# A change to a kernel

A Trainium2 kernel in Tile for eight cores. Each change is traced through the code before it is run; then its result is given, and at the end why.

## The inputs

From the reference program:

~~~python
kernel_name = 'mk_adj_ffn_d2_adj_r2_eb4aef'
~~~

The reference program's inputs, by name, type and shape, before any split over the cores:

~~~text
x: bfloat16 [8192, 128]
adj: bfloat16 [8192, 8192]
L0_gnn_W: bfloat16 [128, 128]
L0_ffn_gate_w: bfloat16 [128, 8]
L0_ffn_gate_b: bfloat16 [8]
L0_ffn_W1: bfloat16 [8, 128, 256]
L0_ffn_b1: bfloat16 [8, 256]
L0_ffn_W2: bfloat16 [8, 256, 128]
L0_ffn_b2: bfloat16 [8, 128]
L1_gnn_weight: bfloat16 [256, 128]
L1_gnn_bias: bfloat16 [128]
L1_ffn_Wg: bfloat16 [128, 8]
L1_ffn_bg: bfloat16 [8]
L1_ffn_W1: bfloat16 [8, 128, 256]
L1_ffn_b1: bfloat16 [8, 256]
L1_ffn_W2: bfloat16 [8, 256, 128]
L1_ffn_b2: bfloat16 [8, 128]
~~~

## The kernel

This version passes the check below. Lines that stand in the diff are not repeated here, as marked.

~~~python
import concourse.bass as bass
import concourse.tile as tile
from concourse import mybir
BF = mybir.dt.bfloat16
F32 = mybir.dt.float32
ALU = mybir.AluOpType
ACTF = mybir.ActivationFunctionType
ET = mybir.EngineType
AXX = mybir.AxisListType.X
GROUPS = [list(range(8))]
P = 128
# ... lines 12 to 18 stand in the diff
def kernel(tc, ins, outs):
    nc = tc.nc
    x, adj, out = ins["x"], ins["adj"], outs[0]
    PE, DVE, ACT, POOL = nc.tensor, nc.vector, nc.scalar, nc.gpsimd
    with (
        tc.sbuf_pool(name="const", bufs=1) as cp,
        tc.sbuf_pool(name="keep", bufs=1) as kp,
        tc.psum_pool(name="acc", bufs=1) as accp,
        tc.psum_pool(name="ph", bufs=3) as php,
        tc.psum_pool(name="py", bufs=2) as pyp,
        tc.psum_pool(name="misc", bufs=1) as mp,
        tc.sbuf_pool(name="small", bufs=2) as sp,
        tc.manual_schedule(engines={ET.PE, ET.DVE, ET.Activation, ET.Pool, ET.SP}),
    ):
        adjT = kp.tile([P, NT, 32, P], F32, name="adjT")
        adjv = adjT[:].bitcast(BF).rearrange("p t b (m q) -> p t b m q", q=2)
        xown = kp.tile([P, NT, P], BF, name="xown")
        xcur = kp.tile([P, NT, P], F32, name="xcur")
        xs = kp.tile([P, NR, NT, P], BF, name="xs")
        yall = xs
        ymine = kp.tile([P, NT, P], BF, name="ymine")
        dis = kp.tile([P, NT], F32, name="dis")
        oall = adjT[:, 0, :, :].bitcast(BF).rearrange("p b m -> p (b m)").rearrange(
            "p (r i d) -> p r i d", r=NR, i=NT)
        omine = ymine
        r0 = nc.sync.partition_id() * 1024
        nc.sync.dma_start(out=xown[:].rearrange("p (g q) d -> p g (q d)", q=2),
                          in_=x[bass.ds(r0, 1024), :].rearrange("(g p q) d -> p g (q d)", p=P, q=2))
        idf = cp.tile([P, P], F32, name="idf")
        idb = cp.tile([P, P], BF, name="idb")
        POOL.memset(idf[:], 0.0)
        POOL.affine_select(out=idf[:], in_=idf[:], compare_op=ALU.not_equal, fill=1.0,
                           base=0, pattern=[[-1, P]], channel_multiplier=1)
        mhalf = cp.tile([P, 8], F32, name="mhalf")
        POOL.memset(mhalf[:], -0.5)
        onec = cp.tile([P, 1], BF, name="onec")
        DVE.memset(onec[:], 1.0)
        ones1 = cp.tile([1, P], BF, name="ones1")
        DVE.memset(ones1[:], 1.0)
        def rstd(dst, var):
            n = var.shape[1]
            POOL.tensor_scalar(dst, var, EPS, None, ALU.add)
            POOL.tensor_tensor(dst, dst, mhalf[:, 0:n], ALU.pow)
        def ln_tile(mv, i, src):
            bn_one(mv, i, src)()
        def bn_one(mv, i, src):
            st = sp.tile([P, 6], F32, name="bnst", bufs=4)
            DVE.bn_stats(st[:], src)
            return lambda: DVE.bn_aggr(mv[:, i, :], st[:])
        def ln_pair(mv, i, srcs):
            for f in [bn_one(mv, i + n, srcs[n]) for n in range(2)]:
                f()
            rstd(mv[:, i:i + 2, 1], mv[:, i:i + 2, 1])
        w0T = cp.tile([P, P], BF, name="w0T")
        w1g = cp.tile([P, 2, P], BF, name="w1g")
        biasg = cp.tile([1, P], BF, name="biasg")
        W1_0 = cp.tile([P, 8, 256], BF, name="W1_0")
        W2_0 = cp.tile([P, 8, 256], BF, name="W2_0")
        wv = xs[:, :, 0:4, :].rearrange("p g j d -> p g (j d)")
        W1 = [W1_0[:], wv[:, :, 0:256]]
        W2 = [W2_0[:], wv[:, :, 256:512]]
        GW = [cp.tile([P, 8], F32, name=f"GW_{l}") for l in range(2)]
        GB = [cp.tile([P, 8], F32, name=f"GB_{l}") for l in range(2)]
        B1 = [cp.tile([P, 16], F32, name=f"B1_{l}") for l in range(2)]
        B2 = [cp.tile([8, P], BF, name=f"B2_{l}") for l in range(2)]
        zrow = cp.tile([1, 512], BF, name="zrow")
        names = [("L0_ffn_gate_w", "L0_ffn_gate_b", "L0_ffn_W1", "L0_ffn_b1", "L0_ffn_W2", "L0_ffn_b2"),
                 ("L1_ffn_Wg", "L1_ffn_bg", "L1_ffn_W1", "L1_ffn_b1", "L1_ffn_W2", "L1_ffn_b2")]
        raww = cp.tile([P, P], BF, name="raww")
        rawg = [cp.tile([P, 8], BF, name=f"rawg{l}") for l in range(2)]
        rawgb = [cp.tile([1, 8], BF, name=f"rawgb{l}") for l in range(2)]
        rawb = [cp.tile([16, P], BF, name=f"rawb{l}") for l in range(2)]
        dn = cp.tile([P, NT], F32, name="dn")
        cwd = nc.dram_tensor("cw_rows", [2, 2, 8, 512], BF)
        def small_loads():
            yield raww[:], ins["L0_gnn_W"][:, :]
            yield w1g[:], ins["L1_gnn_weight"].rearrange("(t p) f -> p t f", p=P)
            yield biasg[:], ins["L1_gnn_bias"].rearrange("(o f) -> o f", o=1)
            for l in range(2):
                g, gb, a, b, c, d = names[l]
                yield rawg[l][:], ins[g][:, :]
                yield rawgb[l][:], ins[gb].rearrange("(o f) -> o f", o=1)
                yield rawb[l][:], ins[b].rearrange("e (t p) -> (e t) p", p=P)
                yield B2[l][:], ins[d][:, :]
        smalls = small_loads()
        def load_small(n):
            for _ in range(n):
                nxt = next(smalls, None)
                if nxt is not None:
                    nc.sync.dma_start(out=nxt[0], in_=nxt[1])
        def prep_small():
            pw = php.tile([P, P], BF, name="pw", tag="ph")
            PE.transpose(pw[:, 0:P], raww[:], idb[:])
            ACT.copy(w0T[:], pw[:, 0:P])
            yield
            for l in range(2):
                POOL.tensor_copy(GW[l][:], rawg[l][:])
                pg = php.tile([P, 8], F32, name="pg", tag="ph")
                PE.matmul(pg[:], lhsT=ones1[:], rhs=rawgb[l][:], start=True, stop=True)
                ACT.copy(GB[l][:], pg[:])
                yield
                pb = php.tile([P, 16], BF, name="pb", tag="ph")
                PE.transpose(pb[:, 0:16], rawb[l][:], idb[0:16, 0:16])
                ACT.copy(B1[l][:], pb[:, 0:16])
                yield
        def load_weights(l, q):
            q.dma_start(out=W1[l], in_=ins[names[l][2]].rearrange("e d h -> d e h"))
            for t in range(2):
                q.dma_start(out=W2[l][:, :, t * P:(t + 1) * P],
                                  in_=ins[names[l][4]].rearrange("e (t p) d -> t p e d", p=P)[t])
        acc = accp.tile([P, 2, 512], F32, name="acc0", tag="acc")
        with (
            tc.sbuf_pool(name="stage", bufs=4) as stp,
# ... lines 132 to 138 stand in the diff
            def load(t):
                for u in range(4):
                    st = stp.tile([P, 2048], BF, name="st")
                    nc.sync.dma_start(out=st[:], in_=adjr[t, u])
                    stages[t, u] = st
            def flip(t, u):
                st = stages.pop((t, u))
                DVE.transpose(adjT[:, t, :, 32 * u:32 * u + 32],
                              st[:].bitcast(F32).rearrange("p (r b k) -> p b r k", r=2, k=16))
                ACT.activation(junk[:], st[:].rearrange("p (r f) -> p r f", r=2)[:, :, 0:AB * 32],
                               ACTF.Copy, accum_out=rsA[:, t, u:u + 1])
            def slots(s):
                t, u0, nu = STAGES[s]
# ... lines 152 to 163 stand in the diff
                    PE.matmul(pw[:], lhsT=idb[:], rhs=adjv[:, 0, 0:4, :, 0], start=True, stop=True)
                    cols -= 512
            def old_new(s):
                t, u0, nu = STAGES[s]
                c0, w = 32 * u0, 32 * nu
                def piece(b, q, xsl):
                    def f():
                        PE.matmul(acc[:, t // 4, (t % 4) * P + c0:(t % 4) * P + c0 + w], lhsT=xsl,
                                  rhs=adjv[:, t, b, c0:c0 + w, q], start=False, stop=False)
# ... lines 173 to 202 stand in the diff
            load(1)
            DVE.memset(zrow[:], 0.0)
            for h in range(2):
                PE.matmul(acc[:, h, :], lhsT=zrow[:, 0:P], rhs=zrow[:], start=True, stop=False)
            warm = sp.tile([P, 1], F32, name="warm")
            ACT.activation(warm[:], mhalf[:, 0:1], ACTF.Gelu)
            mv0 = sp.tile([P, NT, 2], F32, name="mv0")
            for h in range(2):
                for f in [bn_one(mv0, i, xown[:, i, :]) for i in range(4 * h, 4 * h + 4)]:
                    f()
                rstd(mv0[:, 4 * h:4 * h + 4, 1], mv0[:, 4 * h:4 * h + 4, 1])
            flip(0, 0)
            for i in range(NT):
                DVE.tensor_scalar(ymine[:, i, :], xown[:, i, :], mv0[:, i, 0:1], mv0[:, i, 1:2],
                                  ALU.subtract, ALU.mult)
            incx = cc.remote_dma_broadcast_einops(xs[:], ymine[:], remote_sem=sems[-1],
                                                  repeat="R (g k) t d -> S (R k) g t d", sizes={"g": 8})
            flip(0, 1)
            selw = cp.tile([P, 32], F32, name="selw")
            DVE.tensor_reduce(selw[:], idf[:].rearrange("p (a m) -> p m a", a=4), AXX, ALU.add)
            gsel = cp.tile([P, 8], F32, name="gsel")
            DVE.tensor_reduce(gsel[:].rearrange("p (u q) -> p u q", q=2),
                              idf[:].rearrange("p (u k q) -> p u q k", u=4, q=2), AXX, ALU.add)
            ksel = cp.tile([P, 16], F32, name="ksel")
# ... lines 227 to 233 stand in the diff
                pd = pds[s] = php.tile([P, 1], F32, name="pd", tag="ph")
                for b in range(AB, 32):
                    for q in range(2):
                        PE.matmul(pd[a:z], lhsT=adjv[:, t, b, a:z, q], rhs=onec[:],
                                  start=(b == AB and q == 0), stop=False)
                for u in range(u0, u0 + nu):
                    PE.matmul(pd[32 * u:32 * u + 32], lhsT=selw[:], rhs=rsA[:, t, u:u + 1],
                              start=False, stop=True, tile_position=(0, 32 * u))
                old_new(s)
                summed.add(s)
            def ev_deg(s):
                t, u0, nu = STAGES[s]
                a, z = 32 * u0, 32 * (u0 + nu)
# ... lines 247 to 280 stand in the diff
                pdis = pyp.tile([P, 2], F32, name="pdis", tag="py")
                for q in range(2):
                    PE.matmul(pdis[h0:h0 + 64, q:q + 1],
                              lhsT=idf[:].rearrange("p (k q) -> p q k", q=2)[:, q, :], rhs=dn[:, t:t + 1],
                              start=True, stop=True)
                ACT.copy(dis[h0:h0 + 64, 2 * (t // 2):2 * (t // 2) + 2], pdis[h0:h0 + 64, :])
            prep = prep_small()
            order = [(t, u) for t in range(NT) for u in range(4)]
            end = {s: 4 * t + u0 + nu - 1 for s, (t, u0, nu) in enumerate(STAGES)}
            LS = len(STAGES) - 1
            for n, (t, u) in enumerate(order):
                if u == 0:
                    if t + 2 < NT:
                        load(t + 2)
                    if t:
# ... lines 296 to 323 stand in the diff
            tc.sbuf_pool(name="cwb", bufs=4) as cbp,
            tc.sbuf_pool(name="work", bufs=2) as wk,
        ):
            class Half:
                pass
            def unpermute(half, a):
                aggT = wk.tile([P, 512], BF, name="aggT")
# ... lines 331 to 367 stand in the diff
                S.pl = mp.tile([P, 4, 8], F32, name="pl", tag="misc")
                for i in range(4):
                    PE.matmul(S.pl[:, i, :], lhsT=S.xf4[:, i, :], rhs=GW[l][:], start=True, stop=True)
            def route(l, S):
                lg = sp.tile([P, 4, 8], F32, name="lg")
                top = sp.tile([P, 4, 8], F32, name="top")
                cw = S.cw = sp.tile([P, 4, 8], F32, name="cw")
                out = [lambda: DVE.tensor_tensor(lg[:], S.pl[:], GB[l][:].unsqueeze(1).broadcast_to([P, 4, 8]), ALU.add)]
                def tops():
                    for i in range(4):
                        DVE.max(top[:, i, :], lg[:, i, :])
                out.append(tops)
                if l == 0:
                    sh = sp.tile([P, 4, 8], F32, name="sh")
                    th = sp.tile([P, 4, 8], F32, name="th")
                    ex = sp.tile([P, 4, 8], F32, name="ex")
                    m = sp.tile([P, 4, 8], F32, name="m")
                    ssum = sp.tile([P, 4], F32, name="ssum")
                    rsum = sp.tile([P, 4], F32, name="rsum")
                    def a1():
                        DVE.tensor_tensor(sh[:], lg[:], bc(top[:, :, 0]), ALU.subtract)
                        ACT.activation(th[:], sh[:], ACTF.Tanh, scale=0.5)
                    out += [
                        a1,
                        lambda: DVE.tensor_tensor(m[:], lg[:], bc(top[:, :, 1]), ALU.is_ge),
                        lambda: DVE.tensor_scalar(sh[:], th[:], -1.0, 1.0, ALU.mult, ALU.add),
                        lambda: DVE.reciprocal(sh[:], sh[:]),
                        lambda: DVE.scalar_tensor_tensor(ex[:], th[:], 1.0, sh[:], ALU.add, ALU.mult),
                        lambda: DVE.tensor_reduce(ssum[:], ex[:], AXX, ALU.add),
                        lambda: DVE.tensor_tensor(m[:], m[:], ex[:], ALU.mult),
                        lambda: DVE.reciprocal(rsum[:], ssum[:]),
                        lambda: DVE.tensor_tensor(cw[:], m[:], bc(rsum[:]), ALU.mult),
                    ]
                else:
                    out.append(lambda: DVE.tensor_tensor(cw[:], lg[:], bc(top[:, :, 1]), ALU.is_ge))
                return out
            def rows(l, S):
                pc = mp.tile([8, 512], F32, name="pc", tag="misc")
                for i in range(4):
                    PE.transpose(pc[:, i * P:(i + 1) * P], S.cw[:, i, :], idf[:])
                S.cwT = sp.tile([8, 512], BF, name="cwT")
                DVE.tensor_copy(S.cwT[:], pc[:])
                dr = cwd[l, S.half]
                nc.sync.dma_start(out=dr, in_=S.cwT[:])
                if S.half == 0:
                    for e in range(0, 8, 2):
                        fetch(l, S, e)
            def fetch(l, S, e):
# ... lines 416 to 514 stand in the diff
                for g in range(8):
                    for j in range(4 * kh, 4 * kh + 4):
                        PE.matmul(acc1[:, h, :], lhsT=yall[:, g, j, :],
                                  rhs=adjv[:, 4 * h:4 * h + 4, 8 * (j // 2) + g, :, j % 2],
                                  start=(kh == 0 and g == 0 and j == 0),
                                  stop=(kh == 1 and g == 7 and j == 7))
                        yield
            for _ in gnn1(0, 0):
                pass
            for half in range(2):
                pt = mp.tile([P, 512], BF, name="pty", tag="misc")
                for i in range(4):
                    PE.transpose(pt[:, i * P:(i + 1) * P], ymine[:, half * 4 + i, :], idb[:])
                yTk = xown[:, 4 * half:4 * half + 4, :].rearrange("p i d -> p (i d)")
                ACT.copy(yTk, pt[:])
                y1T.append(yTk)
            for _ in gnn1(0, 1):
                pass
            load_weights(1, nc.sync)
            for _ in gnn1(1, 0):
                pass
            ccm = tc.collective(replica_groups=GROUPS, shared_outs=[adjT[:, 0, :, :]], sems=2)
            cc = ccm.__enter__()
            sems = cc.sems
            ov = out.rearrange("(r g p q) d -> g p r (q d)", r=NR, g=4, q=2)
            def project(half):
                aggT = unpermute(half, acc1)
                po = pyp.tile([P, 4, P], F32, name="po", tag="py")
                for i in range(4):
                    PE.matmul(po[:, i, :], lhsT=y1T[half][:, i * P:(i + 1) * P], rhs=w1g[:, 0, :], start=True, stop=False)
                    PE.matmul(po[:, i, :], lhsT=ones1[:], rhs=biasg[:], start=False, stop=False)
                    PE.matmul(po[:, i, :], lhsT=aggT[:, i * P:(i + 1) * P], rhs=w1g[:, 1, :], start=False, stop=True)
# ... lines 547 to 580 stand in the diff
~~~

## The check

Each version is built for the chip and then run in the instruction-level simulator with its race detector on. The run must end, and the outputs must be finite and agree with the reference within bounds. A version can fail by a data race, a semaphore race, a deadlock, NaN or inf, wrong values, a read of memory that it has not written, or a refusal by the build. The simulator fills memory that was never written with NaN and refuses most reads of bytes that still belong to an earlier tile. Tile gives a tile its slot at its first write; tiles of one tag take their slots in the order in which the code first writes them, while other ready work may be reordered; a deadlock over slots is found when the kernel is built.

## Change 1, to the kernel above

~~~diff
--- before.py
+++ after.py
@@ -12,7 +12,7 @@
 NT = 8
 NR = 8
 EPS = 1e-5
-AB = 24
+AB = 20
 STAGES = [(t, 0, 4) for t in range(6)] + [(6, 0, 2), (6, 2, 2), (7, 0, 2), (7, 2, 2)]
 def input_shard_spec():
     return {"adj": (("core_a", "core_b", "hbm"), None)}
@@ -132,7 +132,7 @@
             tc.sbuf_pool(name="pha", bufs=1) as pa,
         ):
             junk = pa.tile([P, 2, AB * 32], BF, name="junk")
-            dstat = pa.tile([P, 3, P], F32, name="dstat")
+            colall = pa.tile([P, len(STAGES), 8], F32, name="colall")
             rsA = pa.tile([P, NT, 4], F32, name="rsA")
             adjr = adj.rearrange("(t u m) (a j) -> t u a m j", u=4, m=32, a=4)
             stages = {}
@@ -152,12 +152,16 @@
                 return [(4 * t + u, q, xs[:, 4 * (t % 2) + u, 2 * (t // 2) + q, :])
                         for u in range(u0, u0 + nu) for q in range(2)]
             fill = []
-            def drain(cols, least=0):
+            def drain(cols, least=0, h=None):
                 least = cols - least
-                while fill and cols > 0:
-                    n, f = fill.pop(0)
-                    f()
-                    cols -= n
+                n = 0
+                while n < len(fill) and cols > 0:
+                    if h is None or fill[n][2] == h:
+                        c, f, _ = fill.pop(n)
+                        f()
+                        cols -= c
+                    else:
+                        n += 1
                 if cols > least:
                     pw = php.tile([P, 512], F32, name="pwarm", tag="ph")
                 while cols > least:
@@ -173,30 +177,32 @@
                     return f
                 for j in sorted(scaled):
                     for sl in slots(j):
-                        fill.append((w, piece(*sl)))
+                        fill.append((w, piece(*sl), t // 4))
             scaled, summed = set(), set()
             def new_k(s):
                 t, u0, nu = STAGES[max(summed)]
                 end = 32 * (u0 + nu)
                 full = t + 1 if end == P else t
-                def piece(n, b, q, xsl, last):
+                def piece(h, b, q, xsl, last):
+                    a, z = 4 * h, min(4 * h + 4, full)
+                    part = end if full == t and t // 4 == h else 0
                     def f():
-                        for h in range(2):
-                            a, z = 4 * h, min(4 * h + 4, full)
-                            if z > a:
-                                PE.matmul(acc[:, h, 0:(z - a) * P], lhsT=xsl, rhs=adjv[:, a:z, b, :, q],
-                                          start=False, stop=last)
-                        if full == t:
+                        if z > a:
+                            PE.matmul(acc[:, h, 0:(z - a) * P], lhsT=xsl, rhs=adjv[:, a:z, b, :, q],
+                                      start=False, stop=last)
+                        if part:
                             o = (t % 4) * P
-                            PE.matmul(acc[:, t // 4, o:o + end], lhsT=xsl, rhs=adjv[:, t, b, 0:end, q],
+                            PE.matmul(acc[:, h, o:o + end], lhsT=xsl, rhs=adjv[:, t, b, 0:end, q],
                                       start=False, stop=False)
-                    return f
+                    c = max(z - a, 0) * P + part
+                    if c:
+                        fill.append((c, f, h))
                 sl = slots(s)
                 for n, (b, q, xsl) in enumerate(sl):
-                    fill.append((full * P + (end if full == t else 0),
-                                 piece(n, b, q, xsl, s == len(STAGES) - 1 and n == len(sl) - 1)))
+                    for h in range(2):
+                        piece(h, b, q, xsl, s == len(STAGES) - 1 and n == len(sl) - 1)
                 scaled.add(s)
-            ccm = tc.collective(replica_groups=GROUPS, shared_outs=[dstat[:], xs[:]], sems=len(STAGES) + 1)
+            ccm = tc.collective(replica_groups=GROUPS, shared_outs=[colall[:], xs[:]], sems=len(STAGES) + 1)
             cc = ccm.__enter__()
             sems = cc.sems
             load(0)
@@ -227,7 +233,7 @@
             DVE.tensor_reduce(ksel[:], idf[:].rearrange("p (u k q) -> p k u q", u=4, q=2),
                               mybir.AxisListType.XY, ALU.add)
             DVE.tensor_copy(idb[:], idf[:])
-            pds, pscs, rows, cols = {}, {}, {}, {}
+            pds, pscs, incs = {}, {}, {}
             def ev_sum(s):
                 t, u0, nu = STAGES[s]
                 a, z = 32 * u0, 32 * (u0 + nu)
@@ -247,34 +253,33 @@
                 deg = sp.tile([P, 1], F32, name="deg")
                 DVE.tensor_copy(deg[a:z], pds[s][a:z])
                 POOL.tensor_tensor(dn[a:z, t:t + 1], deg[a:z], mhalf[a:z, 0:1], ALU.pow)
+                gd = gds[s] = sp.tile([P, 8], F32, name="gd")
+                POOL.tensor_scalar(gd[a:z], gsel[a:z], dn[a:z, t:t + 1], None, ALU.mult)
+            gds = {}
             def ev_psc(s):
                 t, u0, nu = STAGES[s]
                 a, z = 32 * u0, 32 * (u0 + nu)
-                dk = sp.tile([P, 16], F32, name="dk")
-                DVE.tensor_scalar(dk[a:z], ksel[a:z], dn[a:z, t:t + 1], None, ALU.mult)
-                psc = pscs[s] = pyp.tile([8, 16], F32, name="psc", tag="py")
-                PE.matmul(psc[0:2 * nu], lhsT=gsel[a:z, 2 * u0:2 * u0 + 2 * nu], rhs=dk[a:z], start=True, stop=True)
+                psc = pscs[s] = pyp.tile([16, 8], F32, name="psc", tag="py")
+                PE.matmul(psc[:, 0:2 * nu], lhsT=ksel[a:z], rhs=gds[s][a:z, 2 * u0:2 * (u0 + nu)], start=True, stop=True)
             def ev_row(s):
-                t, u0, nu = STAGES[s]
-                row = sp.tile([8, 16], F32, name="row")
-                ACT.copy(row[0:2 * nu], pscs[s][0:2 * nu])
-                dt = dstat[32 * (s % 4):32 * (s % 4) + 2 * nu, s // 4, :]
-                inc = cc.remote_dma_broadcast_einops(dt, row[0:2 * nu], remote_sem=sems[s], repeat="R g k -> S g (R k)")
+                n = 2 * STAGES[s][2]
+                row = sp.tile([16, 8], F32, name="row")
+                ACT.copy(row[:, 0:n], pscs[s][:, 0:n])
+                incs[s] = cc.remote_dma_broadcast_einops(colall[:, s, 0:n], row[:, 0:n], remote_sem=sems[s],
+                                                         repeat="R k c -> S (R k) c")
+            def ev_wait(s):
                 if s == 0:
                     cc.wait_inc(sems[-1], incx, acquire=[xs[:]])
-                cc.wait_inc(sems[s], inc, acquire=[dt])
-            def ev_pcol(s):
-                t, u0, nu = STAGES[s]
-                pcol = cols[s] = mp.tile([P, 8], F32, name="pcol", tag="misc")
-                p0, n = 32 * (s % 4), 2 * nu
-                PE.transpose(pcol[:, 0:n], dstat[p0:p0 + n, s // 4, :], idf[p0:p0 + n, p0:p0 + n])
+                cc.wait_inc(sems[s], incs[s], acquire=[colall[:, s, 0:2 * STAGES[s][2]]])
             def ev_scale(s):
-                n = 2 * STAGES[s][2]
-                col = sp.tile([P, 8], F32, name="col")
-                DVE.tensor_copy(col[:, 0:n], cols[s][:, 0:n])
                 for n, (b, q, xsl) in enumerate(slots(s)):
-                    eng = POOL if s < 6 and n >= 5 else DVE
-                    eng.tensor_scalar(xsl, xsl, col[:, n:n + 1], None, ALU.mult)
+                    c = colall[:, s, n:n + 1]
+                    if s < 6 and n >= 6:
+                        POOL.tensor_scalar(xsl, xsl, c, None, ALU.mult)
+                    elif s < 6 and n >= 4:
+                        ACT.activation(xsl, xsl, ACTF.Copy, scale=c)
+                    else:
+                        DVE.tensor_scalar(xsl, xsl, c, None, ALU.mult)
                 new_k(s)
             def ev_dis(t):
                 h0 = 64 * (t % 2)
@@ -296,28 +301,31 @@
                         load_small(3)
                 if n >= 2:
                     flip(t, u)
-                for s in range(LS + 1):
-                    when = (0, 0, 1, 1, 2, 2) if s >= 6 else (0, 0, 1, 1, 3, 3)
-                    for f, d in zip((ev_sum, ev_deg, ev_psc, ev_row, ev_pcol, ev_scale), when):
-                        if n == end[s] + d and not (s == LS and f is not ev_sum):
+                for s in range(LS, -1, -1):
+                    for f, d in ((ev_sum, 0), (ev_deg, 0), (ev_psc, 1), (ev_row, 1), (ev_wait, 2), (ev_scale, 3)):
+                        if n == end[s] + d:
                             f(s)
                 if u == 3 and t >= 1:
                     ev_dis(t - 1)
                 if n >= 21:
                     next(prep, None)
-                drain(2900 if n >= 16 else 2000, 1200 if n >= 12 else 0)
+                ends = n in end.values()
+                drain((2200 if ends else 3200) if n >= 16 else 2000, 1200 if n >= 12 else 0)
             s = LS
-            ev_deg(s)
-            drain(1500)
+            ev_scale(s - 1)
+            drain(2000, 0, 0)
             ev_psc(s)
             ev_row(s)
             ev_dis(NT - 1)
             load_weights(0, nc.scalar)
-            drain(4500)
-            ev_pcol(s)
-            drain(10 ** 9)
+            left = 4800
+            for h in range(2):
+                n = min(left, sum(c for c, _, hh in fill if hh == h))
+                drain(n, 0, h)
+                left -= n
+            ev_wait(s)
             ev_scale(s)
-            drain(10 ** 9)
+            drain(10 ** 9, 0, 0)
             ccm.__exit__(None, None, None)
         with (
             tc.sbuf_pool(name="hid", bufs=11) as hp,
@@ -331,37 +339,34 @@
                 ACT.copy(aggT[:].rearrange("d (g q p) -> d g q p", g=2, q=2),
                          a[:, half, :].rearrange("d (g p q) -> d g q p", g=2, q=2))
                 return aggT
-            def norm_in(half, upd, mix=()):
+            def norm_in(half, upd, between=()):
                 S = Half()
-                S.half, S.h, S.cb = half, {}, {}
+                S.half, S.h, S.cb, S.xf = half, {}, {}, []
                 mv = sp.tile([P, 4, 2], F32, name="mv")
-                mix = list(mix)
-                def other(n):
-                    for f in mix[:n]:
-                        f()
-                    del mix[:n]
-                for i in (0, 2):
+                def step1(i):
                     upd(i)
                     upd(i + 1)
+                def step2(i):
                     ln_pair(mv, i, [xcur[:, half * 4 + i + n, :] for n in range(2)])
-                    other(3)
-                S.xf = []
-                for i in range(4):
-                    xf = wk.tile([P, P], F32, name="xf", bufs=4)
-                    DVE.tensor_scalar(xf[:], xcur[:, half * 4 + i, :], mv[:, i, 0:1], mv[:, i, 1:2],
+                def xf(i):
+                    x_ = wk.tile([P, P], F32, name="xf", bufs=4)
+                    DVE.tensor_scalar(x_[:], xcur[:, half * 4 + i, :], mv[:, i, 0:1], mv[:, i, 1:2],
                                       ALU.subtract, ALU.mult)
-                    S.xf.append(xf)
-                    other(2)
-                other(100)
+                    S.xf.append(x_)
+                S.upd = [lambda i=i: step1(i) for i in (0, 2)]
+                S.ln = [lambda i=i: step2(i) for i in (0, 2)]
+                S.xfs = [lambda i=i: xf(i) for i in range(4)]
                 return S
-            def norm_T(S):
+            def norm_T(S, rest=()):
                 pt = php.tile([P, 4, P], F32, name="ptn", tag="ph")
                 for i in range(4):
                     PE.transpose(pt[:, i, :], S.xf[i][:], idf[:])
                 S.xb = wk.tile([P, 512], BF, name="xnT")
                 S.xf4 = wk.tile([P, 4, P], F32, name="xfT", bufs=1)
-                DVE.tensor_copy(S.xb[:], pt[:].rearrange("p a b -> p (a b)"))
-                ACT.copy(S.xf4[:], pt[:])
+                ACT.copy(S.xb[:], pt[:].rearrange("p a b -> p (a b)"))
+                for f in rest:
+                    f()
+                DVE.tensor_copy(S.xf4[:], pt[:])
             def bc(ap):
                 return ap.unsqueeze(2).broadcast_to([P, 4, 8])
             def logits(l, S):
@@ -416,99 +421,124 @@
                 t = cbp.tile([P, 2, 512], BF, name="cb")
                 nc.sync.dma_start(out=t[:], in_=cwd[l, S.half][e:e + 2, :].unsqueeze(0).broadcast_to([P, 2, 512]))
                 S.cb[e], S.cb[e + 1] = t[:, 0, :], t[:, 1, :]
-            def mm1(l, S, u):
+            def mm1(l, S, u, warm):
                 e, hh = u // 2, u % 2
                 if hh == 0:
                     S.h[e] = hp.tile([P, 2, 512], BF, name="hT")
                 ph = php.tile([P, 512], F32, name="ph", tag="ph")
+                if warm:
+                    PE.matmul(ph[:, 0:256], lhsT=idb[:], rhs=adjv[:, 4:6, 0, :, 0], start=True, stop=True)
                 PE.matmul(ph[:], lhsT=W1[l][:, e, hh * P:(hh + 1) * P], rhs=S.xb[:], start=True, stop=True)
                 ACT.activation(S.h[e][:, hh, :], ph[:], ACTF.Gelu, bias=B1[l][:, u:u + 1])
-            def mm2(l, S, e, done):
+            def mm2(l, S, e, last):
                 h = S.h[e]
-                DVE.tensor_tensor(h[:], h[:], S.cb[e].unsqueeze(1).broadcast_to([P, 2, 512]), ALU.mult)
+                cuts = (slice(0, 1), slice(1, 2)) if last else (slice(0, 2),)
                 if e == 0:
                     S.py = pyp.tile([P, 4, P], F32, name="py", tag="py")
                     PE.matmul(S.py[:].rearrange("p a b -> p (a b)"), lhsT=zrow[:, 0:P], rhs=zrow[:], start=True, stop=False)
                     for i in range(4):
                         PE.matmul(S.py[:, i, :], lhsT=S.cwT[:, i * P:(i + 1) * P], rhs=B2[l][:], start=False, stop=False)
-                for i in range(4):
-                    for hh in range(2):
-                        PE.matmul(S.py[:, i, :], lhsT=h[:, hh, i * P:(i + 1) * P],
-                                  rhs=W2[l][:, e, hh * P:(hh + 1) * P], start=False, stop=(e == 7 and i == 3 and hh == 1))
-                if e == 7:
-                    done(S)
+                for c in cuts:
+                    n = c.stop - c.start
+                    DVE.tensor_tensor(h[:, c, :], h[:, c, :], S.cb[e].unsqueeze(1).broadcast_to([P, n, 512]), ALU.mult)
+                    for i in range(4):
+                        for hh in range(c.start, c.stop):
+                            PE.matmul(S.py[:, i, :], lhsT=h[:, hh, i * P:(i + 1) * P],
+                                      rhs=W2[l][:, e, hh * P:(hh + 1) * P], start=False,
+                                      stop=(e == 7 and i == 3 and hh == 1))
             def layer(l, S0, S1, hooks, start, done):
-                pend = []
+                pend, late = [], []
+                def second(S, e):
+                    mm2(l, S, e, S is S1 and e == 7)
+                    if late:
+                        late.pop(0)()
+                    if e == 7:
+                        late.extend(done(S))
+                    if S is not S1 and e % 2:
+                        S1.wait = getattr(S1, "wait", []) + [e - 1]
+                    while hasattr(S1, "cwT") and getattr(S1, "wait", []):
+                        fetch(l, S1, S1.wait.pop(0))
                 for u in range(32):
                     S = (S0, S1)[u // 16]
-                    mm1(l, S, u % 16)
+                    mm1(l, S, u % 16, u < start)
                     for f in hooks.get(u, ()):
                         f()
                     if u % 2:
                         pend.append((max(u + 1, start), S, (u % 16) // 2))
                     if pend and pend[0][0] <= u:
-                        second(l, S1, done, *pend.pop(0)[1:])
+                        second(*pend.pop(0)[1:])
                 for _, S, e in pend:
-                    second(l, S1, done, S, e)
-            def second(l, S1, done, S, e):
-                mm2(l, S, e, done)
-                if S is not S1 and e % 2:
-                    S1.wait = getattr(S1, "wait", []) + [e - 1]
-                while hasattr(S1, "cwT") and getattr(S1, "wait", []):
-                    fetch(l, S1, S1.wait.pop(0))
+                    second(S, e)
+                for f in late:
+                    f()
             def keep_warm(n):
                 pw = php.tile([P, 512], F32, name="pwarm", tag="ph")
                 for _ in range(n):
                     PE.matmul(pw[:], lhsT=idb[:], rhs=adjv[:, 4:8, 0, :, 0], start=True, stop=True)
-            ccm = tc.collective(replica_groups=GROUPS, shared_outs=[xs[:]], sems=2)
-            cc = ccm.__enter__()
-            sems = cc.sems
+            cc0 = []
             def upd0(half, po):
                 def f(i):
                     ii = half * 4 + i
                     DVE.scalar_tensor_tensor(xcur[:, ii, :], po[:, i, :], dis[:, ii:ii + 1], xown[:, ii, :],
                                              ALU.mult, ALU.add)
                 return f
-            pos = []
-            for half in range(2):
+            def start0(half):
                 aggT = unpermute(half, acc)
                 po = pyp.tile([P, 4, P], F32, name="po", tag="py")
                 for i in range(4):
                     PE.matmul(po[:, i, :], lhsT=aggT[:, i * P:(i + 1) * P], rhs=w0T[:], start=True, stop=True)
-                pos.append(po)
-            keep_warm(8)
-            S0 = norm_in(0, upd0(0, pos[0]))
-            norm_T(S0)
-            S1 = Half()
+                return norm_in(half, upd0(half, po))
+            def run(fs):
+                for f in fs:
+                    f()
+            def weave(a, b):
+                b = list(b)
+                for n, f in enumerate(a):
+                    f()
+                    if b:
+                        b.pop(0)()
+                run(b)
+            S1 = []
+            S0 = start0(0)
+            weave(S0.upd, S0.ln)
+            run(S0.xfs)
+            drain(5600)
+            norm_T(S0, [lambda: drain(10 ** 9), lambda: S1.append(start0(1)), lambda: run(S1[0].upd)])
+            S1 = S1[0]
             def mid0():
                 logits(0, S0)
-                S1.__dict__.update(norm_in(1, upd0(1, pos[1]), route(0, S0)).__dict__)
+                run(S1.ln)
+                weave(route(0, S0), S1.xfs)
             def done0(S):
                 half = S.half
                 xh = xcur[:, 4 * half:4 * half + 4, :]
-                DVE.tensor_tensor(xh, S.py[:], xh, ALU.add)
                 mv = sp.tile([P, 4, 2], F32, name="mvy")
-                for i in (0, 2):
-                    ln_pair(mv, i, [xcur[:, half * 4 + i + n, :] for n in range(2)])
-                for i in range(4):
-                    ii = half * 4 + i
-                    DVE.tensor_scalar(ymine[:, ii, :], xcur[:, ii, :], mv[:, i, 0:1], mv[:, i, 1:2],
-                                      ALU.subtract, ALU.mult)
-                yv = yall[:, :, half * 4:half * 4 + 4, :]
-                inc = cc.remote_dma_broadcast_einops(yv, ymine[:, half * 4:half * 4 + 4, :], sizes={"g": 8},
-                                                     remote_sem=sems[half], repeat="R (g k) i d -> S (R k) g i d")
-                cc.wait_inc(sems[half], inc, acquire=[yv])
-            def run(fs):
-                for f in fs:
-                    f()
+                def a():
+                    DVE.tensor_tensor(xh, S.py[:], xh, ALU.add)
+                    for i in (0, 2):
+                        ln_pair(mv, i, [xcur[:, half * 4 + i + n, :] for n in range(2)])
+                def b():
+                    for i in range(4):
+                        ii = half * 4 + i
+                        DVE.tensor_scalar(ymine[:, ii, :], xcur[:, ii, :], mv[:, i, 0:1], mv[:, i, 1:2],
+                                          ALU.subtract, ALU.mult)
+                    yv = yall[:, :, half * 4:half * 4 + 4, :]
+                    cc, sems = cc0[1], cc0[1].sems
+                    inc = cc.remote_dma_broadcast_einops(yv, ymine[:, half * 4:half * 4 + 4, :], sizes={"g": 8},
+                                                         remote_sem=sems[half], repeat="R (g k) i d -> S (R k) g i d")
+                    cc.wait_inc(sems[half], inc, acquire=[yv])
+                return [a, b]
+            def open0():
+                ccm = tc.collective(replica_groups=GROUPS, shared_outs=[xs[:]], sems=2)
+                cc0.extend([ccm, ccm.__enter__()])
             layer(0, S0, S1, {
                 1: [mid0],
-                10: [lambda: rows(0, S0)],
+                9: [lambda: rows(0, S0), open0],
                 12: [lambda: norm_T(S1)],
-                14: [lambda: logits(0, S1), lambda: run(route(0, S1))],
-                23: [lambda: rows(0, S1)],
-            }, 20, done0)
-            ccm.__exit__(None, None, None)
+                13: [lambda: logits(0, S1), lambda: run(route(0, S1))],
+                18: [lambda: rows(0, S1)],
+            }, 18, done0)
+            cc0[0].__exit__(None, None, None)
             y1T = []
             acc1 = accp.tile([P, 2, 512], F32, name="acc1", tag="acc")
             def gnn1(kh, h):
@@ -547,34 +577,39 @@
                 def f(i):
                     ii = half * 4 + i
                     DVE.scalar_tensor_tensor(xcur[:, ii, :], po[:, i, :], 0.0, xcur[:, ii, :], ALU.max, ALU.add)
-                return norm_in(half, f)
+                S = norm_in(half, f)
+                weave(S.upd, S.ln)
+                run(S.xfs)
+                return S
             rest = gnn1(1, 1)
             def some(n):
                 for _ in range(n):
                     next(rest, None)
             some(3)
             T0 = project(0)
-            some(16)
+            some(13)
             norm_T(T0)
             T1 = Half()
             def done1(S):
                 half = S.half
-                om = omine[:, half * 4:half * 4 + 4, :]
-                DVE.tensor_tensor(om, S.py[:], xcur[:, half * 4:half * 4 + 4, :], ALU.add)
-                o = oall[:, :, half * 4:half * 4 + 4, :]
-                inc = cc.remote_dma_broadcast_einops(o, om, remote_sem=sems[half], repeat="R p i d -> S p R i d")
-                cc.wait_inc(sems[half], inc, acquire=[o])
-                for c in range(2 * half, 2 * half + 2):
-                    nc.sync.dma_start(out=ov[c], in_=oall[:, :, 2 * c:2 * c + 2, :].rearrange("p r q d -> p r (q d)"))
+                def a():
+                    om = omine[:, half * 4:half * 4 + 4, :]
+                    DVE.tensor_tensor(om, S.py[:], xcur[:, half * 4:half * 4 + 4, :], ALU.add)
+                    o = oall[:, :, half * 4:half * 4 + 4, :]
+                    inc = cc.remote_dma_broadcast_einops(o, om, remote_sem=sems[half], repeat="R p i d -> S p R i d")
+                    cc.wait_inc(sems[half], inc, acquire=[o])
+                    for c in range(2 * half, 2 * half + 2):
+                        nc.sync.dma_start(out=ov[c], in_=oall[:, :, 2 * c:2 * c + 2, :].rearrange("p r q d -> p r (q d)"))
+                return [a]
             def mid1():
                 logits(1, T0)
                 run(route(1, T0))
-            hooks = {u: [lambda: some(2)] for u in range(0, 7)}
+            hooks = {u: [lambda: some(2)] for u in range(0, 8)}
             hooks[1].append(mid1)
-            hooks[7] = [lambda: T1.__dict__.update(project(1).__dict__)]
-            hooks[8] = [lambda: rows(1, T0)]
+            hooks[8] = [lambda: T1.__dict__.update(project(1).__dict__)]
+            hooks[9] = [lambda: rows(1, T0)]
             hooks[14] = [lambda: norm_T(T1)]
-            hooks[17] = [lambda: logits(1, T1), lambda: run(route(1, T1))]
-            hooks[23] = [lambda: rows(1, T1)]
+            hooks[15] = [lambda: logits(1, T1), lambda: run(route(1, T1))]
+            hooks[19] = [lambda: rows(1, T1)]
             layer(1, T0, T1, hooks, 18, done1)
             ccm.__exit__(None, None, None)
~~~

### Trace

**Step 1. The hunks in order.**
- `AB` 24 to 20: the `junk` width, the ACT/PE split of the degree sum.
- `dstat` becomes `colall` [P,10,8] F32 in `pha`.
- `drain` gains a filter `h`; `fill` entries become triples.
- `old_new` and `new_k`: pieces now belong to one half (bank) of `acc`.
- First collective shares `colall` instead of `dstat`.
- `gd`, `psc` [16,8], `row` [16,8], `ev_wait`; `ev_pcol` and its `misc` tile are gone; `ev_scale` uses POOL, ACT and DVE.
- Loop order over stages reversed; the tail is reworked; half 1 of `fill` survives into the next block.
- `norm_in`, `norm_T`, `mm1`, `mm2`, `layer`, `done0`, `done1` are reworked; `open0` enters the second collective inside a hook.
- Layer 1: `some(13)`, hooks moved by one or more.

**Step 2. AB.** The ACT sum reads `[:, :, 0:AB * 32]`, 640 of 1024 per half, into `junk` [P,2,640]. The PE sum runs `range(AB, 32)` with `start=(b == AB and q == 0)`. Blocks 0..19 and 20..31 cover all 32 once.

**Step 3. Do the split pieces still cover each pair once?** Ends are 3,7,...,23 for stages 0..5, then 25,27,29,31. Scales fall at end+3: 6,...,26, then 28 and 30; stages 8 and 9 scale after the loop. No scale shares an n with a sum, so reversing the stage order changes no membership of `scaled` or `summed`.
- First: `new_k(0)` at n=6, max(summed)=0, full=1. h=0: a=0, z=1, c=128. h=1: a=4, z=1, c=0, not appended.
- Middle: `new_k(7)` at n=30, max(summed)=8, t=7, end=64, full=7. h=0: 512 columns. h=1: 4..7 gives 384, plus part 64 at o=384. `old_new(9)` at n=31 then covers stages 0..7.
- Last: `new_k(8)` and `new_k(9)` see 9, full=8, 512 columns for each half. The final slot carries `stop` for both halves.
The coverage is exact.

**Step 4. The filter in `drain`.** With h=0, entries of half 1 are skipped by `n += 1`, and order within a half is kept, so the `stop` piece of each half is last in it. When `least` is 0, `least = cols`, and `cols > least` is false: no `pwarm` tile is taken. This also holds for `drain(5600)` after `norm` starts.

**Step 5. Is the column vector the same?** `psc[k,c] = sum_p ksel[p,k] * gsel[p,c] * dn[p]`, the transpose of the former product. Operands `ksel[a:z]` and `gd[a:z, 2*u0:...]` share partitions, start 0 or 64, with K=128 or 64; the output is [16, 8 or 4]. `gd[a:z]` is written by POOL in `ev_deg` at end, after `dn` on the same range, all in SBUF, and read at end+1. Stage 9 gets its `ev_deg` at n=31 now that the exclusion is removed; `gds = {}` exists before any call.

The send maps "R k c -> S (R k) c": 16 source partitions onto 16R..16R+15, giving `colall[16R+k, s, c]`, matching `xs`, whose partitions are also (R k) in `incx`. The scalar `colall[:, s, n:n + 1]` follows the order of `slots`: u outer, q inner, c=2(u-u0)+q. Columns 4..7 of two-block stages are neither written nor read.

**Step 6. Does a reader come before a wait?** `ev_wait(s)` at end+2 acquires `colall[:, s, 0:2*nu]`; the scale is at end+3. Stage 0 also waits `incx`. Stage 8 waits at n=31 and scales after the loop; stage 9 has `ev_wait(s)` directly before `ev_scale(s)`. Each stage has its own semaphore, so no other increment can meet its wait. `row` has 2 slots; `row(s+2)` is written after `ev_wait(s)`.

**Step 7. The new ACT scale.** `ACT.activation(xsl, xsl, ACTF.Copy, scale=c)` takes a [P,1] fp32 SBUF scale. The Trainium skill, "ScalarE: Activation LUTs", allows per-partition pointer scales, and Copy is among the functions found in every set. POOL takes n=6,7 and touches only SBUF.

**Step 8. Half 1 outliving the collective and `pha`.** The closures hold `adjv`, `xs` and `acc`, all in outer pools; none reads `colall` or `junk`. All stage semaphores are waited for before the exit, so no remote write to `colall` remains. Is `acc` half 0 read while PE writes half 1? `acc` [P,2,512] F32 puts each half in its own 2 KiB bank, and the Trainium skill ("PSUM — Partial Sum Buffer") gives collisions per bank and quadrant. `start0(0)` follows `drain(10 ** 9, 0, 0)`; `start0(1)` follows the unfiltered drain in `rest`. `open0` at u=9 comes after every one of those `xs` reads, so the collective's sharing of `xs` follows its old readers.

**Step 9. Slots in layer 0.**
- `py`, 2 slots: po0, po1, S0.py (u=18), S1.py (u=26). po0 is freed by `S0.upd`, po1 by `S1[0].upd` inside `norm_T`. S0.py is read by `a` at u=26 after S1.py takes the second slot; no third is needed.
- `misc`, 1 slot: pl, pc (9), pl (13), pc (18); each is read before the next is written.
- `xf`, 4 slots: S1's are written in `mid0`, after `norm_T(S0)`. `xfT`, 1 slot: `logits(0, S0)` at u=1, rewritten at u=12.
- `hT`, 11 slots: at u=18 ten tiles; the eleventh at u=20, after e0 and e1 have been consumed. Then one is consumed per u against half of one taken.
- `cb`, 4 slots: S1's fetch for e=0 comes after `mm2` of S0 e=1 (u=19), and `rows(0, S1)` ran in the hook at 18.

**Step 10. `mm2` and `late`.** The last pair cuts into hh=0 and hh=1; each DVE multiply precedes its matmuls, and the final one is i=3, hh=1 with `stop`. S0's e=7 is at u=25; `a` runs at 26 and `b` at 27; `cc0` was filled at 9. S1's e=6 and e=7 are done after the loop, then `late`. The collective exits after that.

**Step 11. The warm matmul.** `ph[:, 0:256]` takes `adjv[:, 4:6, 0, :, 0]`, 2 x 128 columns; the following `start=True` overwrites it, both on PE. In layer 1 the shared region is `adjT[:, 0, :, :]`, so t=4,5 is not written by peers.

**Step 12. Does gnn1(1, 1) finish before `project(1)`?** It has 8 x 4 = 32 matmuls. 3 + 13 + 8 x 2 = 32, the last at u=7; `project(1)` is at u=8. The count is exact, with no margin needed. `T1` then takes a finished `xf` list; `norm_T(T1)` 14, `logits` 15, `rows` 19, first `mm2` of T1 at 26. `rows(1, T0)` at 9 precedes its `mm2` at 18.

**Step 13. Weighing.** No place led to a fault. The riskiest new access is the reading of `acc` half 0 while half 1 still accumulates; it closes on `drain(10 ** 9, 0, 0)` and on the separate banks. The tight count of 32 closes on `range(0, 8)`. What remains is how the builder treats a Copy with a pointer scale and entering a collective inside a hook. The forecast is that the version passes.

Verdict before the run: it passes the check (chance of passing: 84 in 100).

### Result

The version passed the check.

## Why change 1 passed

A near version failed with a data race:

~~~text
concourse.bass_interp.WorkerRaceCondition: Worker process crashed during simulation: 1 (exit code 1), 2 (exit code 1), 3 (exit code 1), 4 (exit code 1), 6 (exit code 1), 7 (exit code 1), 8 (exit code 1)
Worker 1 raised bass_rust.RaceCondition: Multi-core race on xs_120: prior op issued by core 0, current op issued by core 4 (detected on core 0)
WRITE(xs_120) without proper synchronization with prior op READ(xs_120) which is core 0 PE instruction #1317, but this WRITE is only synchronized with core 0 PE instructions through #1292.
Prior Instruction I-3457 :  PE Ldweights in=[dt.bfloat16@xs_120_set+3072:[[8192, 128], [1, 128]]] tile_size=(128, 128) tile_position=(0, 0)  layer=timed_kernel
[cut]
~~~

From that version to this one:

~~~diff
--- before.py
+++ after.py
@@ -476,7 +476,5 @@
                 for _ in range(n):
                     PE.matmul(pw[:], lhsT=idb[:], rhs=adjv[:, 4:8, 0, :, 0], start=True, stop=True)
-            ccm = tc.collective(replica_groups=GROUPS, shared_outs=[xs[:]], sems=2)
-            cc = ccm.__enter__()
-            sems = cc.sems
+            cc0 = []
             def upd0(half, po):
                 def f(i):
@@ -526,16 +524,20 @@
                                           ALU.subtract, ALU.mult)
                     yv = yall[:, :, half * 4:half * 4 + 4, :]
+                    cc, sems = cc0[1], cc0[1].sems
                     inc = cc.remote_dma_broadcast_einops(yv, ymine[:, half * 4:half * 4 + 4, :], sizes={"g": 8},
                                                          remote_sem=sems[half], repeat="R (g k) i d -> S (R k) g i d")
                     cc.wait_inc(sems[half], inc, acquire=[yv])
                 return [a, b]
+            def open0():
+                ccm = tc.collective(replica_groups=GROUPS, shared_outs=[xs[:]], sems=2)
+                cc0.extend([ccm, ccm.__enter__()])
             layer(0, S0, S1, {
                 1: [mid0],
-                9: [lambda: rows(0, S0)],
+                9: [lambda: rows(0, S0), open0],
                 12: [lambda: norm_T(S1)],
                 13: [lambda: logits(0, S1), lambda: run(route(0, S1))],
                 18: [lambda: rows(0, S1)],
             }, 18, done0)
-            ccm.__exit__(None, None, None)
+            cc0[0].__exit__(None, None, None)
             y1T = []
             acc1 = accp.tile([P, 2, 512], F32, name="acc1", tag="acc")
@@ -586,5 +588,5 @@
             some(3)
             T0 = project(0)
-            some(12)
+            some(13)
             norm_T(T0)
             T1 = Half()
~~~

The weakest place is `xs`. Half 1's leftover pieces in `fill` still use slices of `xs` as `lhsT` after the first block, and the second collective lets peers push `ymine` into that same buffer.

Here `open0` enters the collective as the second hook at u=9. Before `layer` starts, `norm_T(S0, ...)` runs `lambda: drain(10 ** 9)`, which issues every remaining piece, so all those reads precede the entry.

The near version entered with `shared_outs=[xs[:]]` before `start0(0)` and before both `drain(5600)` and `drain(10 ** 9)`. Its message names a peer WRITE to `xs` from core 4, ordered with core 0's PE only through #1292, and a READ of `xs` at #1317 by an Ldweights. The message does not name the source line of that read, but the code leaves one candidate: between that entry and the reads held back by `acquire=[yv]`, the late half-1 pieces are the only PE work that takes `xs` as `lhsT`.

The other differing line, `some(12)` to `some(13)`, does not bear on this race. With 12 the count is 3 + 12 + 16 = 31, so the last matmul of `gnn1(1, 1)` was never issued; that is a second fault, which the message does not report.

The deciding rule comes from the message and the differing lines: entering a collective orders a peer's write only after the owner's accesses to the shared buffer issued before the entry, so the entry itself does not protect later reads of that buffer. `cc.wait_inc(..., acquire=[yv])` could not help: it orders only this core's later accesses, not its earlier reads against the incoming write.

On a chip. No chip run of this version is shown, and a pass in the simulator leaves that open.

The trace in hindsight. The forecast was right. Step 8 decided it: "`open0` at u=9 comes after every one of those `xs` reads". Step 13 ranks the wrong access as riskiest: it names `acc` half 0, while the near run broke on peers writing `xs`. Step 6 closes `row` weakly with "`row(s+2)` is written after `ev_wait(s)`": the order in the code is true, but `wait_inc` executes nothing there and acquires `colall`, so it does not protect `row`. Step 8's "All stage semaphores are waited for before the exit" is loose in the same way: the counts hold back the `ev_scale` reads of `colall`, which are issued before the exit, and `ev_wait` itself holds nothing. The recounts hold: 3 + 13 + 16 = 32, S0's last `mm2` at u=25, and 384 + 64 columns in `new_k(7)`. The pass settles for the simulator both open doubts, the pointer scale on Copy and the entry inside a hook.

To carry over. When deferred work that reads a buffer is carried past a collective's boundary, check that the next collective sharing that buffer is entered only after the last deferred read is issued; a later wait on the incoming data does not cover those reads.
